# A change to a kernel

A Trainium2 kernel in Tile for eight cores. Each change is traced through the code before it is run; then its result is given, and at the end why.

## The inputs

From the reference program:

~~~python
kernel_name = 'mk_sandwich_d1_jaxref_r4_2120cc'
_drawn_inputs = setup_float32
def setup_float32(seed: int=0):
    np.random.seed(seed)
    _w = jnp.asarray
    def _L0_attn_setup():
        import jax, jax.numpy as jnp
        import numpy as np
        DIM = 512
        HIDDEN = 1024
        BATCH = 4
        SEQ = 512
        key = jax.random.key(0)
        ks = jax.random.split(key, 4)
        scale_in = 1.0 / np.sqrt(DIM)
        scale_out = 1.0 / np.sqrt(HIDDEN)
        return {'x': jax.random.normal(ks[0], (BATCH, SEQ, DIM), dtype=jnp.float32), 'W_in': jax.random.normal(ks[1], (HIDDEN, DIM), dtype=jnp.float32) * scale_in, 'b_in': jnp.zeros((HIDDEN,), dtype=jnp.float32), 'W_out': jax.random.normal(ks[2], (DIM, HIDDEN), dtype=jnp.float32) * scale_out, 'b_out': jnp.zeros((DIM,), dtype=jnp.float32), 'gamma': jnp.ones((HIDDEN,), dtype=jnp.float32), 'beta': jnp.zeros((HIDDEN,), dtype=jnp.float32)}
    _L0_attn_in = _L0_attn_setup()
    def _L0_ffn_setup():
        import jax, jax.numpy as jnp
        import numpy as np
        B, S, H, I = (1, 64, 512, 1536)
        def _quantized_matmul(x, w, scale):
            wq = w.astype(jnp.float8_e4m3fn).astype(x.dtype)
            y = jnp.einsum('bsi,io->bso', x, wq)
            return y * scale
        key = jax.random.key(0)
        ks = jax.random.split(key, 7)
        return {'x': jax.random.normal(ks[0], (B, S, H), dtype=jnp.float32), 'gate_w': jax.random.normal(ks[1], (H, I), dtype=jnp.float32) * 0.02, 'up_w': jax.random.normal(ks[2], (H, I), dtype=jnp.float32) * 0.02, 'down_w': jax.random.normal(ks[3], (I, H), dtype=jnp.float32) * 0.02, 'gate_scale': jax.random.uniform(ks[4], (I,), dtype=jnp.float32, minval=0.5, maxval=1.5), 'up_scale': jax.random.uniform(ks[5], (I,), dtype=jnp.float32, minval=0.5, maxval=1.5), 'down_scale': jax.random.uniform(ks[6], (H,), dtype=jnp.float32, minval=0.5, maxval=1.5)}
    _L0_ffn_in = _L0_ffn_setup()
    _d = {'L0_attn_x': _L0_attn_in['x'], 'L0_attn_W_in': _L0_attn_in['W_in'], 'L0_attn_b_in': _L0_attn_in['b_in'], 'L0_attn_W_out': _L0_attn_in['W_out'], 'L0_attn_b_out': _L0_attn_in['b_out'], 'L0_attn_gamma': _L0_attn_in['gamma'], 'L0_attn_beta': _L0_attn_in['beta'], 'L0_ffn_gate_w': _L0_ffn_in['gate_w'], 'L0_ffn_up_w': _L0_ffn_in['up_w'], 'L0_ffn_down_w': _L0_ffn_in['down_w'], 'L0_ffn_gate_scale': _L0_ffn_in['gate_scale'], 'L0_ffn_up_scale': _L0_ffn_in['up_scale'], 'L0_ffn_down_scale': _L0_ffn_in['down_scale']}
    _x0 = _d['L0_attn_x']
    _d['L0_attn_x'] = jax.random.normal(jax.random.fold_in(jax.random.key(0), 1), (2, 1024, 512), dtype=_x0.dtype)
    del _x0
    return _d
def setup_float32(seed=0):
    import zlib
    import numpy as np
    out = dict(_drawn_inputs(seed))
    spreads = {'L0_attn_b_in': (0.0, 0.1),
     'L0_attn_b_out': (0.0, 0.1),
     'L0_attn_gamma': (1.0, 0.2),
     'L0_attn_beta': (0.0, 0.1)}
    factors = {}
    for name, (base, spread) in spreads.items():
        noise = np.random.default_rng([zlib.crc32(name.encode()), seed]).standard_normal(out[name].shape)
        drawn = base * np.exp(spread * noise) if base else spread * noise
        out[name] = jnp.asarray(drawn.astype(out[name].dtype))
    for name, factor in factors.items():
        out[name] = (out[name] * factor).astype(out[name].dtype)
    return out
def setup_inputs():
    return {k: jnp.asarray(v).astype(jnp.bfloat16) for k, v in setup_float32(0).items()}
~~~

## The kernel

This version passes the check below.

~~~python
import itertools
import numpy as np
import concourse.bass as bass
from concourse import mybir
from concourse.kernels.custom_comms.operand import get_peer_info
from concourse.libnrt import PhysicalAddress, logical_to_physical_core_id
from concourse.masks import make_identity
BF = mybir.dt.bfloat16
F32 = mybir.dt.float32
I32 = mybir.dt.int32
U16 = mybir.dt.uint16
ACT = mybir.ActivationFunctionType
OP = mybir.AluOpType
L = 8
H = L // 2
WARM = 64
TOK = 256
MEET = 4
HALO = WARM + L
HC = HALO // L
T = HALO + TOK
C = TOK // L
CC = C + 1
TC = HC + C
NS = 4
EPS = 1e-5
NQ = 1536
WORDER = (("d", 0), ("g", 0), ("g", 1), ("d", 1), ("g", 2), ("g", 3), ("d", 2), ("u", 0), ("u", 1), ("d", 3), ("u", 2), ("u", 3))
def input_shard_spec():
    return {}
def kernel(tc, ins, outs):
    nc = tc.nc
    x, out = ins["L0_attn_x"], outs[0]
    xf = x[:, :, :].rearrange("b s d -> (b s) d")
    w_in, w_out = ins["L0_attn_W_in"], ins["L0_attn_W_out"]
    pid_sp = nc.sync.partition_id()
    mask_np = np.ones((8, 128), np.float32)
    mask_np[0] = 0.0
    mask_np[4] = 0.0
    mask_dram = nc.inline_tensor(mask_np)
    with tc.tile_pool(name="const", bufs=1) as cp, tc.tile_pool(name="work", bufs=2) as wp, \
            tc.tile_pool(name="psz", bufs=6, space=bass.MemoryType.PSUM) as ppz, \
            tc.tile_pool(name="psb", bufs=2, space=bass.MemoryType.PSUM) as ppb, \
            tc.manual_schedule():
        def psz(shape, dt, nm):
            return ppz.tile(shape, dt, name=nm, tag="z")
        def psb(shape, dt, nm):
            return ppb.tile(shape, dt, name=nm, tag="b")
        winT = [cp.tile([128, 4, 256], BF, name=f"winT{i}") for i in range(4)]
        woT = cp.tile([128, 8, 512], BF, name="woT")
        xt = [cp.tile([128, 512], BF, name=f"xt{i}") for i in range(2)]
        xh = cp.tile([HALO, 512], BF, name="xh")
        def half_rows(v, h):
            return v.rearrange("(c h e) d -> h c e d", h=2, e=H)[h]
        nc.scalar.dma_start_transpose(out=winT[0][:], in_=w_in[:256, :])
        nc.sync.dma_start(out=xt[0][:], in_=half_rows(xf[bass.ds(pid_sp * TOK, TOK), :], 0))
        nc.sync.dma_start(out=xt[1][:], in_=half_rows(xf[bass.ds(pid_sp * TOK, TOK), :], 1))
        hoff = (pid_sp * TOK + (2048 - HALO)) % 2048
        nc.sync.dma_start(out=xh[:], in_=xf[bass.ds(hoff, HALO), :])
        mask = cp.tile([128, 1], F32, name="mask")
        nc.sync.dma_start(out=mask[:], in_=mask_dram[bass.ds(pid_sp, 1), :].rearrange("o p -> p o"))
        for i in range(1, 4):
            nc.sync.dma_start_transpose(out=winT[i][:], in_=w_in[256 * i:256 * i + 256, :])
        nc.sync.dma_start_transpose(out=woT[:], in_=w_out[:, :])
        bout = cp.tile([1, 512], BF, name="bout")
        nc.sync.dma_start(out=bout[:], in_=ins["L0_attn_b_out"][:].rearrange("(o d) -> o d", o=1))
        gw = ins["L0_ffn_gate_w"][:, :].rearrange("(k p) i -> p k i", p=128)
        uw = ins["L0_ffn_up_w"][:, :].rearrange("(k p) i -> p k i", p=128)
        dw = ins["L0_ffn_down_w"][:, :].rearrange("(k p) h -> p k h", p=128)
        raw = {}
        dsc = cp.tile([128, 512], BF, name="dsc")
        for nm, k in WORDER:
            t = cp.tile([128, NQ], BF, name=f"raw{nm}{k}")
            if nm == "d":
                nc.sync.dma_start(out=t[:].rearrange("p (a h) -> p a h", a=3), in_=dw[:, 3 * k:3 * k + 3, :])
            else:
                nc.sync.dma_start(out=t[:], in_=(gw if nm == "g" else uw)[:, k, :])
            raw[nm, k] = t
        nc.sync.dma_start(out=dsc[:], in_=ins["L0_ffn_down_scale"][:].rearrange("(o d) -> o d", o=1).broadcast_to([128, 512]))
        ident = cp.tile([128, 128], BF, name="ident")
        make_identity(nc, ident[:])
        vec = cp.tile([48, 128], BF, name="vec")
        for nm, r0, n in (("L0_attn_gamma", 0, 8), ("L0_attn_b_in", 8, 8), ("L0_attn_beta", 16, 8),
                          ("L0_ffn_gate_scale", 24, 12), ("L0_ffn_up_scale", 36, 12)):
            nc.gpsimd.dma_start(out=vec[r0:r0 + n, :], in_=ins[nm][:].rearrange("(g p) -> g p", p=128))
        zero = cp.tile([128, 512], BF, name="zero")
        nc.vector.memset(zero[:], 0.0)
        stall = cp.tile([128, 9, 9], F32, name="stall")
        nc.vector.memset(stall[:], 0.0)
        nc.vector.memset(stall[:, :, 8:9], 512 * EPS)
        ystall = cp.tile([128, 3, 15], F32, name="ystall")
        nc.vector.memset(ystall[:], 0.0)
        nc.vector.memset(ystall[:, :, 14:15], 512 * EPS)
        mvall = cp.tile([128, 9, 2], F32, name="mvall")
        rsall = cp.tile([128, 9], F32, name="rsall")
        mhalf = cp.tile([128, 1], F32, name="mhalf")
        nc.vector.memset(mhalf[:], -0.5)
        ones = cp.tile([1, 128], BF, name="ones")
        nc.vector.memset(ones[:], 1.0)
        onef = cp.tile([128, 1], F32, name="onef")
        nc.vector.memset(onef[:], 1.0)
        init = cp.tile([128, 2, CC], BF, name="init")
        nc.gpsimd.memset(init[:], 0.0)
        def spin(n, cols=512):
            wu = psz([128, 512], F32, "wu")
            for _ in range(n):
                nc.tensor.matmul(wu[:, :cols], lhsT=zero[:, :128], rhs=zero[:, :cols], start=True, stop=True)
        def stats(src, parts, n):
            nc.vector.bn_stats(out=stall[:parts, n, 0:6], in_=src)
            nc.vector.bn_aggr(out=mvall[:parts, n, :], in_=stall[:parts, n, :])
            nc.gpsimd.tensor_tensor(out=rsall[:parts, n:n + 1], in0=mvall[:parts, n, 1:2], in1=mhalf[:parts, :], op=OP.pow)
        def center(out, src, parts, n):
            nc.vector.tensor_scalar(out=out, in0=src, scalar1=mvall[:parts, n, 0:1], scalar2=rsall[:parts, n:n + 1],
                                    op0=OP.subtract, op1=OP.mult)
        xT = cp.tile([128, 4, T], BF, name="xT")
        xTm = xT[:, :, HALO:].rearrange("p k (c h e) -> p k h c e", h=2, e=H)
        def x_t(n, eng, ps=psb):
            parts = srcs[n][1]
            pt = ps([128, 4, 128], BF, "ptx")
            for k in range(4):
                nc.tensor.transpose(pt[:, k, :parts], xns[n][:parts, k * 128:(k + 1) * 128], ident[:parts, :parts])
            copy = nc.vector.tensor_copy if eng is nc.vector else nc.scalar.copy
            if n < 2:
                copy(xTm[:, :, n, :, :], pt[:].rearrange("p k (c e) -> p k c e", e=H))
            else:
                copy(xT[:, :, :HALO], pt[:, :, :HALO])
        srcs = ((xt[0], 128), (xt[1], 128), (xh, HALO))
        xns = [wp.tile([128, 512], BF, name=f"xn{n}") for n in range(3)]
        def bn(n):
            src, parts = srcs[n]
            nc.vector.bn_stats(out=stall[:parts, n, 0:6], in_=src[:, :])
        def agg(n):
            parts = srcs[n][1]
            nc.vector.bn_aggr(out=mvall[:parts, n, :], in_=stall[:parts, n, :])
            nc.gpsimd.tensor_tensor(out=rsall[:parts, n:n + 1], in0=mvall[:parts, n, 1:2], in1=mhalf[:parts, :], op=OP.pow)
        def norm(n):
            src, parts = srcs[n]
            center(xns[n][:parts, :], src[:, :], parts, n)
        U = [cp.tile([128, 2, T], BF, name=f"U{i}") for i in range(NS)]
        Uv = [u[:].rearrange("p g (c e) -> p g c e", e=L) for u in U]
        pus = {}
        def u_mm(gs, n):
            for g in gs:
                if g not in pus:
                    pus[g] = psz([128, T], F32, "pu")
                pu, u = pus[g], U[g // 2]
                out = pu[:, HALO:].rearrange("p (c h e) -> p h c e", h=2, e=H)[:, n] if n < 2 else pu[:, :HALO]
                rhs = (lambda k: xTm[:, k, n, :, :]) if n < 2 else (lambda k: xT[:, k, :HALO])
                for k in range(4):
                    nc.tensor.matmul(out, lhsT=winT[g // 2][:, k, g % 2 * 128:g % 2 * 128 + 128], rhs=rhs(k), start=(k == 0), stop=(k == 3), skip_group_check=True)
        def u_main(g):
            nc.scalar.activation(U[g // 2][:, g % 2, HALO:], pus[g][:, HALO:], ACT.Identity, bias=bias[:, g:g + 1])
        def u_out(g):
            if g % 2:
                nc.vector.scalar_tensor_tensor(out=U[g // 2][:, g % 2, :], in0=pus[g][:], scalar=bias[:, g:g + 1], in1=inside[:],
                                               op0=OP.add, op1=OP.mult)
            else:
                nc.scalar.activation(U[g // 2][:, g % 2, :HALO], pus[g][:, :HALO], ACT.Identity, scale=mask[:, 0:1], bias=biasm[:, g:g + 1])
                u_main(g)
        spin(12)
        bn(0)
        agg(0)
        bn(1)
        agg(1)
        norm(0)
        bn(2)
        x_t(0, nc.vector, psz)
        agg(2)
        norm(1)
        spin(1)
        u_mm((0, 1), 0)
        x_t(1, nc.scalar, psz)
        norm(2)
        u_mm((2, 3), 0)
        pv = psb([128, 48], BF, "pv")
        nc.tensor.transpose(pv[:], vec[:], ident[:48, :48])
        vT = cp.tile([128, 48], F32, name="vT")
        nc.vector.tensor_copy(vT[:], pv[:])
        bias = cp.tile([128, 8], F32, name="bias")
        nc.vector.tensor_add(bias[:], vT[:, 8:16], vT[:, 16:24])
        biasm = cp.tile([128, 8], F32, name="biasm")
        nc.vector.tensor_scalar(out=biasm[:], in0=bias[:], scalar1=mask[:, 0:1], scalar2=None, op0=OP.mult)
        inside = cp.tile([128, T], BF, name="inside")
        nc.vector.tensor_scalar(out=inside[:], in0=zero[:, :T], scalar1=1.0, scalar2=None, op0=OP.add)
        nc.vector.tensor_scalar(out=inside[:, :HALO], in0=zero[:, :HALO], scalar1=mask[:, 0:1], scalar2=None, op0=OP.add)
        for j in range(2):
            nc.gpsimd.tensor_scalar(out=init[:, j, 0:1], in0=mask[:], scalar1=-1.0, scalar2=1.0, op0=OP.mult, op1=OP.mult)
            nc.gpsimd.tensor_copy(init[:, j, 1:2], mask[:])
        diag = [cp.tile([128, 2, 128], BF, name=f"diag{i}") for i in range(NS)]
        for g in range(8):
            nc.gpsimd.tensor_scalar(out=diag[g // 2][:, g % 2, :], in0=ident[:], scalar1=vT[:, g:g + 1],
                                    scalar2=1.0, op0=OP.mult, op1=OP.mult)
        u_mm((0, 1), 1)
        x_t(2, nc.vector, psz)
        u_mm((2, 3), 1)
        for g in range(4):
            u_mm((g,), 2)
            u_out(g)
        for g in range(4, 8):
            for n in (0, 1, 2):
                u_mm((g,), n)
            u_out(g)
        xc = [cp.tile([128, 512], F32, name=f"xc{h}") for h in range(2)]
        vx1 = cp.tile([128, 2], F32, name="vx1")
        nc.gpsimd.tensor_scalar(out=vx1[:], in0=mvall[:, 0:2, 1], scalar1=1.0, scalar2=1.0, op0=OP.add, op1=OP.mult)
        for h in range(2):
            nc.gpsimd.tensor_scalar(out=xc[h][:], in0=xt[h][:], scalar1=mvall[:, h, 0:1], scalar2=2.0 / 512, op0=OP.subtract, op1=OP.mult)
        def quant(nm, k):
            r = raw[nm, k]
            tag = "d" if nm == "d" else "w"
            m = wp.tile([128, NQ], BF, name="qm" + tag)
            tt = wp.tile([128, NQ], BF, name="qt" + tag)
            yield lambda: nc.vector.tensor_scalar(out=m[:].bitcast(U16), in0=r[:].bitcast(U16), scalar1=0x7F80, scalar2=None, op0=OP.bitwise_and)
            yield lambda: nc.vector.tensor_scalar(out=m[:], in0=m[:], scalar1=2.0 ** -6, scalar2=24.0, op0=OP.max, op1=OP.mult)
            if nm == "d" or (nm, k) == WORDER[-1]:
                nc.gpsimd.tensor_add(tt[:], r[:], m[:])
                nc.gpsimd.tensor_sub(r[:], tt[:], m[:])
            else:
                yield lambda: nc.vector.tensor_add(tt[:], r[:], m[:])
                yield lambda: nc.vector.tensor_sub(r[:], tt[:], m[:])
        wsum = cp.tile([128, 12], F32, name="wsum")
        wmean = cp.tile([128, 12], F32, name="wmean")
        def scale_down(k):
            v = raw["d", k][:].rearrange("p (a h) -> p a h", a=3)
            rows = slice(3 * k, 3 * k + 3)
            for a in range(3):
                yield lambda a=a: nc.vector.tensor_tensor_reduce(out=v[:, a, :], in0=v[:, a, :], in1=dsc[:], scale=1.0, scalar=0.0,
                                                                 op0=OP.mult, op1=OP.add, accum_out=wsum[:, 3 * k + a:3 * k + a + 1])
            yield lambda: nc.vector.tensor_scalar(out=wmean[:, rows], in0=wsum[:, rows], scalar1=1.0 / 512, scalar2=None, op0=OP.mult)
            def shifted():
                for a in range(3):
                    nc.vector.tensor_scalar(out=v[:, a, :], in0=v[:, a, :], scalar1=wmean[:, 3 * k + a:3 * k + a + 1], scalar2=None,
                                            op0=OP.subtract)
            yield shifted
        def dve_work():
            todo = [quant(nm, k) for nm, k in WORDER] + [scale_down(k) for k in range(4)]
            active = []
            while todo or active:
                if todo and len(active) < 2:
                    active.append(todo.pop(0))
                q = active.pop(0)
                op = next(q, None)
                if op:
                    yield op
                    active.append(q)
        st0 = [cp.tile([128, 2, CC], BF, name=f"st{i}") for i in range(NS)]
        S = [[cp.tile([128, 2, CC, H], BF, name=f"S{h}_{i}") for i in range(NS)] for h in range(2)]
        AHEAD = 2
        def run(steps, after=None):
            zs = {}
            def prefill(n):
                if n < len(steps):
                    i, c0, cols, e, _, _ = steps[n]
                    zs[n] = psz([128, 2, CC], F32, "z")
                    nc.tensor.matmul(zs[n][:, :, :cols], lhsT=ident[:], rhs=Uv[i][:, :, c0:c0 + cols, e], start=True, stop=False,
                                     skip_group_check=True)
            for n in range(AHEAD):
                prefill(n)
            for n, (i, c0, cols, e, src, dst) in enumerate(steps):
                z = zs.pop(n)
                for j in range(2):
                    nc.tensor.matmul(z[:, j, :cols], lhsT=diag[i][:, j, :], rhs=src(j), start=False, stop=True, skip_group_check=True)
                nc.scalar.activation(dst, z[:, :, :cols], ACT.Tanh)
                prefill(n + AHEAD)
                if after:
                    after(n)
        def main_pass(lo, first):
            steps = []
            for t in range(L):
                h, e = divmod(t, H)
                for i in range(NS):
                    if e:
                        src = (lambda j, i=i, h=h, e=e: S[h][i][:, j, lo:, e - 1])
                    elif h:
                        src = (lambda j, i=i: S[0][i][:, j, lo:, H - 1])
                    else:
                        src = (lambda j, i=i: first(i, j))
                    steps.append((i, WARM // L + lo, CC - lo, t, src, S[h][i][:, :, lo:, e]))
            return steps
        pys = [None, None]
        HALVES = (slice(0, 256), slice(256, 512))
        def y_bias(h):
            nc.tensor.matmul(pys[h][:], lhsT=ones[:], rhs=bout[:], start=True, stop=False, skip_group_check=True)
        def y_mm(h, g, a=slice(0, 512)):
            nc.tensor.matmul(pys[h][:, a], lhsT=S[h][g // 2][:, g % 2, 1:, :], rhs=woT[:, g, a], start=False, stop=(g == 7),
                             skip_group_check=True)
        steps = []
        cur = [init for _ in range(NS)]
        early = [cp.tile([128, 2, CC], BF, name=f"early{i}") for i in range(NS)]
        for k in range(WARM):
            for i in range(NS):
                nt = st0[i] if k == WARM - 1 else early[i] if k == WARM - L + MEET else wp.tile([128, 2, CC], BF, name=f"s{i}")
                steps.append((i, k // L, CC, k % L, (lambda j, t=cur[i]: t[:, j, :]), nt[:]))
                cur[i] = nt
        steps += main_pass(0, lambda i, j: st0[i][:, j, :])
        recv = [nc.dram_tensor(f"recv{n}", [8, 128, w], BF) for n, w in enumerate((512, 256, 256))]
        work = dve_work()
        def filler(n):
            k, i = divmod(n, NS)
            if i == NS - 1:
                if 2 <= k < WARM - 2:
                    op = next(work, None)
                    if op:
                        op()
            if k == WARM + MEET:
                meet(i)
            if k == WARM + MEET + 1 and i == 0:
                edge_sum()
            if k == WARM + MEET + 2 and i == NS - 1:
                edge_up()
            if k in (WARM + 1, WARM + 2) and i == 1:
                h = k - WARM - 1
                pys[h] = psb([128, 512], F32, "py")
                y_bias(h)
            if k in (WARM + 5, WARM + 6) and i == 1:
                y_mm(0, k - WARM - 5)
        apart = cp.tile([128, NS, 2, C], BF, name="apart")
        edge = cp.tile([128, 1], F32, name="edge")
        flag0 = cp.tile([1, 1], F32, name="flag0")
        def meet(i):
            nc.vector.tensor_tensor(out=apart[:, i], in0=early[i][:, :, 1:], in1=S[MEET // H][i][:, :, :C, MEET % H], op=OP.not_equal)
        def edge_sum():
            nc.vector.tensor_reduce(out=edge[:], in_=apart[:].rearrange("p i g c -> p (i g c)"), axis=mybir.AxisListType.X, op=OP.add)
        def edge_up():
            pe = psz([1, 1], F32, "pe")
            nc.tensor.matmul(pe[:], lhsT=onef[:], rhs=edge[:], start=True, stop=True)
            nc.vector.tensor_copy(flag0[:], pe[:])
        run(steps, filler)
        unmet = nc.alloc_registers("unmet")
        for r in unmet:
            nc.reg_load(r, flag0[:].bitcast(I32))
        D = cp.tile([128, NS, 2, C], BF, name="D")
        flag = cp.tile([1, 1], F32, name="flag")
        dabs = cp.tile([128, NS * 2 * C], BF, name="dabs")
        dsum = cp.tile([128, 1], F32, name="dsum")
        def differ(i, c0):
            nc.gpsimd.tensor_sub(D[:, i, :, c0:], st0[i][:, :, 1 + c0:], S[1][i][:, :, c0:C, H - 1])
        def flag_sum():
            nc.scalar.activation(dabs[:], D[:].rearrange("p i g c -> p (i g c)"), ACT.Abs, accum_out=dsum[:])
        def flag_up():
            pf = psz([1, 1], F32, "pf")
            nc.tensor.matmul(pf[:], lhsT=dsum[:], rhs=onef[:], start=True, stop=True)
            nc.scalar.copy(flag[:], pf[:])
        warm = cp.tile([128, 1], F32, name="warm")
        nc.scalar.activation(warm[:], mhalf[:], ACT.Silu)
        for a in HALVES:
            for g in range(2, 8):
                y_mm(0, g, a)
        for g in range(8):
            y_mm(1, g)
        res = [cp.tile([128, w], BF, name=f"res{n}") for n, w in enumerate((512, 256, 256))]
        x1 = [cp.tile([128, 512], F32, name=f"x1{i}") for i in range(2)]
        f = [cp.tile([128, 12, 128], BF, name=f"f{h}") for h in range(2)]
        hT = [[cp.tile([128, 2, 128], BF, name=f"hT{h}_{a}") for a in range(2)] for h in range(2)]
        hn = [[cp.tile([128, 256], BF, name=f"hn{h}_{a}") for a in range(2)] for h in range(2)]
        cov = cp.tile([128, 2], F32, name="cov")
        cov2 = cp.tile([128, 2, 2], F32, name="cov2")
        junk = cp.tile([128, 512], BF, name="junk")
        v2 = cp.tile([128, 2], F32, name="v2")
        mr = cp.tile([128, 2], F32, name="mr")
        m2 = cp.tile([128, 2], F32, name="m2")
        r2 = cp.tile([128, 2], F32, name="r2")
        def mid(h):
            n = 3 + h
            one = slice(h, h + 1)
            r, my = rsall[:, n:n + 1], mvall[:, n, 0:1]
            def covar(k):
                a = HALVES[k]
                nc.vector.tensor_tensor_reduce(out=junk[:, a], in0=pys[h][:, a], in1=xc[h][:, a], scale=1.0, scalar=0.0, op0=OP.mult,
                                               op1=OP.add, accum_out=cov2[:, h, k:k + 1])
            nc.vector.bn_stats(out=ystall[:, h, 0:6], in_=pys[h][:, HALVES[0]])
            covar(0)
            nc.vector.bn_stats(out=ystall[:, h, 6:12], in_=pys[h][:, HALVES[1]])
            nc.vector.bn_aggr(out=mvall[:, n, :], in_=ystall[:, h, :])
            nc.gpsimd.tensor_tensor(out=r, in0=mvall[:, n, 1:2], in1=mhalf[:], op=OP.pow)
            yield
            nc.gpsimd.tensor_tensor(out=mr[:, one], in0=my, in1=r, op=OP.mult)
            covar(1)
            nc.vector.tensor_tensor(out=cov[:, one], in0=cov2[:, h, 0:1], in1=cov2[:, h, 1:2], op=OP.add)
            yield
            nc.vector.scalar_tensor_tensor(out=v2[:, one], in0=r, scalar=-EPS, in1=cov[:, one], op0=OP.mult, op1=OP.add)
            nc.vector.tensor_scalar(out=m2[:, one], in0=my, scalar1=r, scalar2=mvall[:, h, 0:1], op0=OP.mult, op1=OP.add)
            nc.vector.tensor_scalar(out=v2[:, one], in0=v2[:, one], scalar1=r, scalar2=vx1[:, one], op0=OP.mult, op1=OP.add)
            nc.gpsimd.tensor_tensor(out=r2[:, one], in0=v2[:, one], in1=mhalf[:], op=OP.pow)
            for a in HALVES:
                if h:
                    yield
                nc.vector.scalar_tensor_tensor(out=x1[h][:, a], in0=pys[h][:, a], scalar=r, in1=xt[h][:, a], op0=OP.mult, op1=OP.add)
            yield
            for a in range(2):
                if h and a:
                    yield
                nc.vector.tensor_scalar(out=hn[h][a][:], in0=x1[h][:, 256 * a:256 * a + 256], scalar1=m2[:, one], scalar2=r2[:, one],
                                        op0=OP.subtract, op1=OP.mult)
            yield
            for a in range(2):
                pt = psz([128, 2, 128], BF, "pth")
                for k in range(2):
                    nc.tensor.transpose(pt[:, k, :], hn[h][a][:, k * 128:(k + 1) * 128], ident[:])
                (nc.vector.tensor_copy if a and h else nc.scalar.copy)(hT[h][a][:], pt[:])
        def shift(h):
            nc.gpsimd.tensor_scalar(out=x1[h][:], in0=x1[h][:], scalar1=mr[:, h:h + 1], scalar2=1.0, op0=OP.subtract, op1=OP.mult)
        def again(n):
            for _ in range(n):
                for i in range(NS):
                    nc.vector.tensor_copy(st0[i][:, :, 1:], S[1][i][:, :, :C, H - 1])
                run(main_pass(1, lambda i, j: st0[i][:, j, 1:]))
        def recheck():
            for i in range(NS):
                differ(i, 1)
            flag_sum()
            flag_up()
            return nc.values_load(flag[:].bitcast(I32), min_val=0, max_val=0x7FFFFFFF) > 0
        def from_the_start():
            pid = nc.partition_id()
            for i in range(NS):
                nc.vector.memset(S[1][i][:, :, 0, H - 1], 0.0)
            with tc.For_i(0, pid % 4 + 1) as b:
                rows = xf[bass.ds((pid // 4) * 1024 + b * TOK, TOK), :]
                for h in range(2):
                    nc.sync.dma_start(out=xt[h][:], in_=half_rows(rows, h))
                for h in range(2):
                    bn(h)
                    agg(h)
                    norm(h)
                    x_t(h, nc.scalar, psz)
                pus.clear()
                for g in range(8):
                    u_mm((g,), 0)
                    u_mm((g,), 1)
                    u_main(g)
                with tc.For_i(0, C) as _:
                    again(1)
                for i in range(NS):
                    nc.vector.tensor_copy(S[1][i][:, :, 0, H - 1], S[1][i][:, :, C, H - 1])
        first, other = mid(0), mid(1)
        for _ in range(3):
            next(first)
        with tc.If(nc.snap(unmet, donate=True, min_val=0, max_val=0x7FFFFFFF) > 0):
            for i in range(NS):
                differ(i, 0)
            again(1)
            with tc.If(recheck()):
                again(4)
                with tc.If(recheck()):
                    from_the_start()
            for h in range(2):
                y_bias(h)
                for g in range(8):
                    y_mm(h, g)
            redo = mid(0)
            for _ in range(3):
                next(redo)
        next(first)
        next(other)
        spin(4)
        next(first, None)
        next(other)
        def gate_up(h, j):
            pgu = psz([128, 2, 128], F32, "pgu")
            for a, nm in enumerate(("g", "u")):
                for k in range(4):
                    nc.tensor.matmul(pgu[:, a, :], lhsT=raw[nm, k][:, j * 128:(j + 1) * 128], rhs=hT[h][k // 2][:, k % 2, :],
                                     start=(k == 0), stop=(k == 3))
            sg = wp.tile([128, 128], BF, name="sg", bufs=4)
            nc.scalar.activation(sg[:], pgu[:, 0, :], ACT.Silu, scale=vT[:, 24 + j:25 + j])
            nc.vector.scalar_tensor_tensor(out=f[h][:, j, :], in0=pgu[:, 1, :], scalar=vT[:, 36 + j:37 + j], in1=sg[:],
                                           op0=OP.mult, op1=OP.mult)
        def down(h, a=slice(0, 512)):
            pd = psb([128, 512], F32, "pd")
            for k in range(12):
                lo = (k % 3) * 512
                nc.tensor.matmul(pd[:, a], lhsT=f[h][:, k, :], rhs=raw["d", k // 3][:, lo + a.start:lo + a.stop],
                                 start=(k == 0), stop=(k == 11))
            return pd
        def last(h, pds):
            for k, (pd, a) in enumerate(zip(pds, HALVES)):
                nc.vector.scalar_tensor_tensor(out=res[1 + k][:] if h else res[0][:, a], in0=pd[:, a], scalar=rsall[:, 7 + h:8 + h], in1=x1[h][:, a],
                                               op0=OP.mult, op1=OP.add)
        of = out[:, :, :].rearrange("b s d -> (b s) d").rearrange("(r c h e) d -> h c e r d", r=8, h=2, e=H)
        ob = out[:, :, :].rearrange("b s d -> (b s) d").rearrange("(c h e) d -> h c (e d)", h=2, e=H)
        of1 = out[:, :, :].rearrange("b s d -> (b s) d").rearrange("(c h e) d -> h c e d", h=2, e=H)[1]
        pieces = ((0, slice(0, 512)), (1, HALVES[0]), (1, HALVES[1]))
        def gather(cc, ns):
            engines = [mybir.EngineType.Pool, mybir.EngineType.SP] + ([mybir.EngineType.Activation] if len(ns) > 1 else [])
            for arm in tc.SwitchCoreId(engines):
                rank = arm.logical % 8
                pa = [PhysicalAddress.from_phys(logical_to_physical_core_id(arm.logical - rank + r, arm.node_id_4), node_id=arm.node_id_4)
                      for r in range(8)]
                for n in ns:
                    h, a = pieces[n]
                    if rank:
                        to = get_peer_info(arm.pa, pa[0])
                        cc.remote_dma(recv[n][rank], res[n][:], remote_sem=cc.sems[n], pid=to.peer_pid,
                                      routing_id=to.peer_routing_id, dma_engine_mask=to.peer_dma_mask)
                    else:
                        if n == ns[0]:
                            cc.wait_entry_barrier(synchronizes=[recv[n][:] for n in ns])
                            for m in ns:
                                (nc.scalar if m == 2 else nc.sync).dma_start(out=of[pieces[m][0], :, :, 0, pieces[m][1]], in_=res[m][:])
                        links = sum(bin(get_peer_info(pa[r], pa[0]).peer_dma_mask).count("1") for r in range(1, 8))
                        cc.wait_inc(cc.sems[n], links, acquire=[recv[n][:]])
                        if n == 0:
                            for lo, hi in ((1, 4), (4, 8)):
                                nc.sync.dma_start(out=ob[0, lo * C:hi * C, :], in_=recv[0][lo:hi].rearrange("r (c e) d -> (r c) (e d)", e=H))
                        else:
                            (nc.scalar if n == 2 else nc.sync).dma_start(out=of1[C:, :, a], in_=recv[n][1:].rearrange("r (c e) d -> (r c) e d", e=H))
        with tc.collective(replica_groups=[list(range(8))], shared_outs=[r[:] for r in recv], sems=3) as cc:
            for j in range(12):
                gate_up(0, j)
                if j < 5 or j == 8:
                    next(other, None)
                else:
                    for op in itertools.islice(work, 3):
                        op()
            for op in work:
                op()
            shift(0)
            shift(1)
            for j in range(2):
                gate_up(1, j)
            pd = down(0)
            for j in range(2, 12):
                gate_up(1, j)
                if j == 3:
                    stats(pd[:], 128, 7)
                if j == 5:
                    last(0, (pd, pd))
            gather(cc, (0,))
            pds = []
            for k, a in enumerate(HALVES):
                pds.append(down(1, a))
                nc.vector.bn_stats(out=ystall[:, 2, 6 * k:6 * k + 6], in_=pds[k][:, a])
            nc.vector.bn_aggr(out=mvall[:, 8, :], in_=ystall[:, 2, :])
            nc.gpsimd.tensor_tensor(out=rsall[:, 8:9], in0=mvall[:, 8, 1:2], in1=mhalf[:], op=OP.pow)
            last(1, pds)
            gather(cc, (1, 2))
~~~

## The check

Each version is built for the chip and then run in the instruction-level simulator with its race detector on. The run must end, and the outputs must be finite and agree with the reference within bounds. A version can fail by a data race, a semaphore race, a deadlock, NaN or inf, wrong values, a read of memory that it has not written, or a refusal by the build. The simulator fills memory that was never written with NaN and refuses most reads of bytes that still belong to an earlier tile. Tile gives a tile its slot at its first write; tiles of one tag take their slots in the order in which the code first writes them, while other ready work may be reordered; a deadlock over slots is found when the kernel is built.

## Change 1, to the kernel above

~~~diff
--- before.py
+++ after.py
@@ -23,6 +23,7 @@
 CC = C + 1
 TC = HC + C
 NS = 4
+EARLY = 3
 EPS = 1e-5
 NQ = 1536
 WORDER = (("d", 0), ("g", 0), ("g", 1), ("d", 1), ("g", 2), ("g", 3), ("d", 2), ("u", 0), ("u", 1), ("d", 3), ("u", 2), ("u", 3))
@@ -39,8 +40,8 @@
     mask_np[4] = 0.0
     mask_dram = nc.inline_tensor(mask_np)
     with tc.tile_pool(name="const", bufs=1) as cp, tc.tile_pool(name="work", bufs=2) as wp, \
-            tc.tile_pool(name="psz", bufs=6, space=bass.MemoryType.PSUM) as ppz, \
-            tc.tile_pool(name="psb", bufs=2, space=bass.MemoryType.PSUM) as ppb, \
+            tc.tile_pool(name="psz", bufs=5, space=bass.MemoryType.PSUM) as ppz, \
+            tc.tile_pool(name="psb", bufs=3, space=bass.MemoryType.PSUM) as ppb, \
             tc.manual_schedule():
         def psz(shape, dt, nm):
             return ppz.tile(shape, dt, name=nm, tag="z")
@@ -142,7 +143,7 @@
         def u_mm(gs, n):
             for g in gs:
                 if g not in pus:
-                    pus[g] = psz([128, T], F32, "pu")
+                    pus[g] = (psb if g == 5 else psz)([128, T], F32, "pu")
                 pu, u = pus[g], U[g // 2]
                 out = pu[:, HALO:].rearrange("p (c h e) -> p h c e", h=2, e=H)[:, n] if n < 2 else pu[:, :HALO]
                 rhs = (lambda k: xTm[:, k, n, :, :]) if n < 2 else (lambda k: xT[:, k, :HALO])
@@ -277,13 +278,27 @@
                         src = (lambda j, i=i: first(i, j))
                     steps.append((i, WARM // L + lo, CC - lo, t, src, S[h][i][:, :, lo:, e]))
             return steps
-        pys = [None, None]
+        pys = {}
         HALVES = (slice(0, 256), slice(256, 512))
-        def y_bias(h):
-            nc.tensor.matmul(pys[h][:], lhsT=ones[:], rhs=bout[:], start=True, stop=False, skip_group_check=True)
+        def y_of(h, k):
+            return pys[0, k][:, :256] if h == 0 else pys[1][:, HALVES[k]]
+        def y_new():
+            pys[0, 0] = psb([128, 512], F32, "py")
+            pys[0, 1] = psb([128, 512], F32, "py")
+            pys[1] = psb([128, 512], F32, "py")
+        def y_cols(h, a):
+            k = a.start // 256
+            return pys[1][:, a] if h else pys[0, k][:, a.start - 256 * k:a.stop - 256 * k]
+        def y_bias(h, a):
+            nc.tensor.matmul(y_cols(h, a), lhsT=ones[:], rhs=bout[:, a], start=(a.start % (512 if h else 256) == 0), stop=False,
+                             skip_group_check=True)
         def y_mm(h, g, a=slice(0, 512)):
-            nc.tensor.matmul(pys[h][:, a], lhsT=S[h][g // 2][:, g % 2, 1:, :], rhs=woT[:, g, a], start=False, stop=(g == 7),
+            nc.tensor.matmul(y_cols(h, a), lhsT=S[h][g // 2][:, g % 2, 1:, :], rhs=woT[:, g, a], start=False, stop=(g == 7),
                              skip_group_check=True)
+        QUARTERS = [slice(128 * k, 128 * k + 128) for k in range(4)]
+        PARTS = (HALVES, (slice(0, 512),))
+        pieces_of_y = [(y_bias, h, a) for h in range(2) for a in QUARTERS]
+        early_y = [(y_mm, 0, g, a) for g in range(EARLY) for a in QUARTERS]
         steps = []
         cur = [init for _ in range(NS)]
         early = [cp.tile([128, 2, CC], BF, name=f"early{i}") for i in range(NS)]
@@ -308,12 +323,14 @@
                 edge_sum()
             if k == WARM + MEET + 2 and i == NS - 1:
                 edge_up()
-            if k in (WARM + 1, WARM + 2) and i == 1:
-                h = k - WARM - 1
-                pys[h] = psb([128, 512], F32, "py")
-                y_bias(h)
-            if k in (WARM + 5, WARM + 6) and i == 1:
-                y_mm(0, k - WARM - 5)
+            if n == NS * (WARM - 4):
+                y_new()
+            if k >= WARM - 4 and pieces_of_y:
+                fn, *args = pieces_of_y.pop(0)
+                fn(*args)
+            if n > NS * (WARM + H) and early_y:
+                fn, *args = early_y.pop(0)
+                fn(*args)
         apart = cp.tile([128, NS, 2, C], BF, name="apart")
         edge = cp.tile([128, 1], F32, name="edge")
         flag0 = cp.tile([1, 1], F32, name="flag0")
@@ -344,7 +361,7 @@
         warm = cp.tile([128, 1], F32, name="warm")
         nc.scalar.activation(warm[:], mhalf[:], ACT.Silu)
         for a in HALVES:
-            for g in range(2, 8):
+            for g in range(EARLY, 8):
                 y_mm(0, g, a)
         for g in range(8):
             y_mm(1, g)
@@ -366,11 +383,11 @@
             r, my = rsall[:, n:n + 1], mvall[:, n, 0:1]
             def covar(k):
                 a = HALVES[k]
-                nc.vector.tensor_tensor_reduce(out=junk[:, a], in0=pys[h][:, a], in1=xc[h][:, a], scale=1.0, scalar=0.0, op0=OP.mult,
+                nc.vector.tensor_tensor_reduce(out=junk[:, a], in0=y_of(h, k), in1=xc[h][:, a], scale=1.0, scalar=0.0, op0=OP.mult,
                                                op1=OP.add, accum_out=cov2[:, h, k:k + 1])
-            nc.vector.bn_stats(out=ystall[:, h, 0:6], in_=pys[h][:, HALVES[0]])
+            nc.vector.bn_stats(out=ystall[:, h, 0:6], in_=y_of(h, 0))
             covar(0)
-            nc.vector.bn_stats(out=ystall[:, h, 6:12], in_=pys[h][:, HALVES[1]])
+            nc.vector.bn_stats(out=ystall[:, h, 6:12], in_=y_of(h, 1))
             nc.vector.bn_aggr(out=mvall[:, n, :], in_=ystall[:, h, :])
             nc.gpsimd.tensor_tensor(out=r, in0=mvall[:, n, 1:2], in1=mhalf[:], op=OP.pow)
             yield
@@ -382,10 +399,10 @@
             nc.vector.tensor_scalar(out=m2[:, one], in0=my, scalar1=r, scalar2=mvall[:, h, 0:1], op0=OP.mult, op1=OP.add)
             nc.vector.tensor_scalar(out=v2[:, one], in0=v2[:, one], scalar1=r, scalar2=vx1[:, one], op0=OP.mult, op1=OP.add)
             nc.gpsimd.tensor_tensor(out=r2[:, one], in0=v2[:, one], in1=mhalf[:], op=OP.pow)
-            for a in HALVES:
+            for k, a in enumerate(HALVES):
                 if h:
                     yield
-                nc.vector.scalar_tensor_tensor(out=x1[h][:, a], in0=pys[h][:, a], scalar=r, in1=xt[h][:, a], op0=OP.mult, op1=OP.add)
+                nc.vector.scalar_tensor_tensor(out=x1[h][:, a], in0=y_of(h, k), scalar=r, in1=xt[h][:, a], op0=OP.mult, op1=OP.add)
             yield
             for a in range(2):
                 if h and a:
@@ -445,9 +462,10 @@
                 with tc.If(recheck()):
                     from_the_start()
             for h in range(2):
-                y_bias(h)
-                for g in range(8):
-                    y_mm(h, g)
+                for a in PARTS[h]:
+                    y_bias(h, a)
+                    for g in range(8):
+                        y_mm(h, g, a)
             redo = mid(0)
             for _ in range(3):
                 next(redo)
~~~

### Trace

1. The hunks in order.
   - Constant `EARLY = 3`.
   - Pools: `psz` goes from 6 to 5 buffers and `psb` from 2 to 3. Each has one tag ("z", "b").
   - `u_mm`: the tile for g == 5 comes from `psb`, the others from `psz`.
   - `pys` becomes a dict. `y_of`, `y_new`, `y_cols`, a sliced `y_bias`, `QUARTERS`, `PARTS` and two work lists are new; `y_mm` now writes to `y_cols(h, a)`.
   - `filler`: `y_new()` at one n, then bias pieces, then early products.
   - The later `y_mm` loop starts at EARLY.
   - `mid` reads y through `y_of`.
   - The repair branch rebuilds y over `PARTS`.

2. PSUM space: 5 + 3 = 8 tiles of one bank each, and a partition has 8 banks of 2 KiB. The largest "z" or "b" tile is [128, 512] F32, 2048 bytes. `pu` is [128, 328] F32, 1312 bytes, with T = 72 + 256. Every tile fits one bank, so the space is exactly full and legal.

3. Does "z" with five slots still serve the prologue? First writes in order: wu, ptx(0), wu, pu0, pu1, ptx(1), pu2, pu3, ptx(2). At ptx(2) the live tiles are pu0 to pu3 and ptx(2), five in all; ptx(1) has been copied out by `x_t(1, nc.scalar, psz)`. The `u_out(g)` calls for g = 0..3 then read pu0 to pu3 for the last time in this phase, and pu4 is first written after them. No live set exceeds five. In `run`, at most three z tiles are live plus `pe`. This closes.

4. The first pass over "b": `pv`, then pu5, then in `y_new` three py tiles. The last read of `pv` is `nc.vector.tensor_copy(vT[:], pv[:])`. pu5's last read is `u_out(5)`, before `run`. So py00 can take the third slot and the other two py tiles the slots of pv and pu5. Nothing blocks here.

5. Trips of `filler`. `y_new` runs at n = 4 * 60 = 240, and in that same call `pieces_of_y.pop(0)` follows, so the names exist before use. The eight bias pieces go out at n = 240..247. `early_y` has 3 * 4 = 12 entries and starts at n = 273 (k = 68, i = 1). There are 64 * 4 + 32 = 288 steps, so n = 273..287 gives 15 trips and the list empties. It needs all of `S[0]`, whose last writes are the steps with k = 67, n = 268..271. All twelve products come after those writes.

6. Does splitting the bias into quarters spoil the accumulation bits? For h = 0 the `start` test is `a.start % 256 == 0`: True for quarters 0 and 2, which are the first writes in two different tiles. Quarters 1 and 3 write with start False at columns 128:256. The Trainium skill's PSUM page says a `first_mm` matmul clears the bits of the whole bank in the quadrants it writes, and a later matmul without it overwrites where the bit is clear. All outputs cover 128 partitions, so quarters 1 and 3 overwrite. For h = 1 only quarter 0 starts, and quarters 1, 2 and 3 overwrite in its cleared bank. Products then add. The values come out as before.

7. Coverage of the products: half 0 takes g = 0..2 in quarters early, g = 3..7 in halves afterwards; half 1 takes g = 0..7 whole. `y_cols(0, slice(256, 512))` gives `pys[0, 1][:, 0:256]`, and `y_of(0, 1)` reads the same columns. `y_cols(1, slice(0, 512))` is the full tile. `y_mm(0, g, a)` is never called with a 512-wide slice for h = 0: the repair branch uses `PARTS[0] = HALVES`. There `y_bias(0, HALVES[1])` has start True in its own bank. Indices close.

8. Operands in `mid`: each Vector instruction still has only one PSUM tensor input, `y_of(h, k)`, beside SBUF tensors. The Trainium skill allows at most one, so these are legal.

9. The other caller of `u_mm`. `from_the_start` runs `pus.clear()` and then, for g in range(8), `u_mm((g,), 0)`. At g == 5 the key is absent, so `(psb if g == 5 else psz)([128, T], F32, "pu")` asks for a new "b" tile inside the loop `with tc.For_i(0, pid % 4 + 1) as b`. Which tiles own the three "b" slots at that point?

10. They are py00, py01 and py1, made once at n = 240. Before the branch, `y_mm` has written all of them and `for _ in range(3): next(first)` has read half 0. After `from_the_start()` returns, the code still executes `y_bias(h, a)` and `y_mm(h, g, a)` into the same three tile objects, since `y_new` is not called again. `redo` reads them, and after the branch `next(first)` reads `y_of(0, k)` for `x1[0]`, and `other = mid(1)` reads `y_of(1, k)`. Hence the last access to every py tile stands later in the program than the first write of this pu5.

11. Could pu5 take any other slot? "b" has `bufs=3`, and the three owners are exactly these tiles; tag "z" is a different pool. A slot is free only after all accessors of its tile. pu5's first matmul therefore waits on a release that comes after the branch, and the branch, scheduled as a unit, cannot finish without that matmul. The wait closes on itself. The scheduler has no reordering out of it: the accesses after the branch cannot be moved ahead of the `If`.

12. Does the branch have to be taken at run time? No: the body of `tc.If(recheck())` is traced and given slots when the kernel is built, whatever `unmet` reads later. In the version before, every pu came from "z" and `x_t(h, nc.scalar, psz)` named psz explicitly, so nothing in `from_the_start` asked for a "b" slot while the y tiles held both.

13. Remaining places. The z tiles in `from_the_start` (ptx, pu with g other than 5, z in `again`) have five slots, with their last reads inside the loop, so they rotate. Later, `down` takes "b" slots after the `mid` reads are issued: three py tiles end and three pd tiles follow. These would be sound.

14. Weighing: bits, indices, slices and spaces close. The one fault is the "b" slot for pu5 in `from_the_start`, with all three slots held by y tiles that are used again later. It is certain on every schedule and is met while slots are assigned, before any simulation. The forecast is a deadlock over slots, found at build.

Verdict before the run: it deadlocks (chance of passing: 4 in 100).

### Result

The version deadlocked.

~~~text
concourse.bass_interp.DeadlockException: Deadlock detected!
Tile pu_3280 (needed by I-2485, BassTileConditionalBlock from kernel.py::460) is waiting for a slot of tag 'b' of pool 'psb' (bufs=3); all of that tag's slots are held by py_1966, py_1967, py_1968.
If the tiles on a line above must be live at the same time, raise bufs= for their tag or give some of them another tag.
Core 0, ins I-3490, InstMatmult from kernel.py::293 deadlocked waiting for instruction I-2485, BassTileConditionalBlock from kernel.py::460 to start in instruction I-3490
Core 0, ins I-3491, InstMatmult from kernel.py::296 deadlocked waiting for instruction I-2988, InstActivation from kernel.py::264 to complete in instruction I-3491
Core 0, ins I-3491, InstMatmult from kernel.py::296 deadlocked waiting for instruction I-3372, InstActivation from kernel.py::264 to complete in instruction I-3491
Core 0, ins I-3491, InstMatmult from kernel.py::296 deadlocked wait
~~~

## Trying a fix

Steps 9 and 12 found this: pu_3280 is pu5 of `from_the_start`, traced inside I-2485, while py_1966 to py_1968 hold all three slots of tag 'b' and are used again inside the branch. A repair must confine psb to the prologue's pu5.

~~~diff
--- before.py
+++ after.py
@@ -141,8 +141,8 @@
         Uv = [u[:].rearrange("p g (c e) -> p g c e", e=L) for u in U]
         pus = {}
-        def u_mm(gs, n):
+        def u_mm(gs, n, ps=psz):
             for g in gs:
                 if g not in pus:
-                    pus[g] = (psb if g == 5 else psz)([128, T], F32, "pu")
+                    pus[g] = ps([128, T], F32, "pu")
                 pu, u = pus[g], U[g // 2]
                 out = pu[:, HALO:].rearrange("p (c h e) -> p h c e", h=2, e=H)[:, n] if n < 2 else pu[:, :HALO]
@@ -200,5 +200,5 @@
         for g in range(4, 8):
             for n in (0, 1, 2):
-                u_mm((g,), n)
+                u_mm((g,), n, psb if g == 5 else psz)
             u_out(g)
         xc = [cp.tile([128, 512], F32, name=f"xc{h}") for h in range(2)]
~~~

The prologue keeps pu5 in "b" before `y_new`; `from_the_start` takes every pu from "z". There each pu is read by `u_main(g)` before the next is written, and `run` holds at most three z tiles, so five slots suffice. The space stays at 8 banks. The remaining risk is a fault that the build stop hid, in the quartered bias or the early products; their bits, columns and trip counts close on recount. A pass is likely. Chance of passing: 90 in 100.

The patched version passed the check.

The run confirms that "z", with five slots, can take pu5 in `from_the_start` and that no other slot fault stood behind the first; the patched version was not run on a chip. The patch cures the fault for the check. It gives up nothing that the change set out: the prologue's pu5 stays in "b". The result does not show whether the repair branch was entered.

## Why change 1 failed

Tile's slot rule decides the case: a tile can take a slot of its tag only after the last use of the tile that holds it, and slots are given for the body of an `If` at build time, whether or not it is entered.

In the kernel before the change every pu came from "z", and the branch took nothing from "b".

On a chip. The build stops while the instructions are being ordered, so no program exists and nothing reaches a chip.

The trace in hindsight. Steps 9 to 12 decided it.

Step 10 is false in "after the branch `next(first)` reads `y_of(0, k)` for `x1[0]`". For h = 0 the loop over HALVES does not yield, so the third `next(first)`, before the branch, already writes `x1[0]`; the call after the branch starts at `hn[0]`. What holds half 0's two tiles is the `y_bias`, `y_mm` and `redo` inside the branch. The same step's "`redo` reads them" is too wide: `redo` is `mid(0)`, which reads half 0's two tiles and not py1.

For step 11 this means that only py1 has its last access after the whole branch. Half 0's tiles have theirs inside the outer `If`, but after the inner block that waits for the slot, so the wait closes for all three.

Step 5 says "It needs all of `S[0]`"; g = 0..2 read only `S[0][0]` and `S[0][1]`.

Step 11 on reordering holds for py1: `mid(1)` reads after the branch what `y_mm` may write inside it. The patched version's pass bears out that five "z" slots are enough and, for the code that the run executed, that the split accumulation gives the right values.

To carry over. When a tile of a shared helper moves to another pool tag, check every caller, including repair branches, and list which tiles hold that tag's slots at each call and whether they are used again afterwards.
